# A change to a kernel

A Trainium2 kernel in raw Bass. Each change is traced through the code before it is run; then its result is given, and at the end why.

## The inputs

From the reference program:

~~~python
kernel_name = 'mk_lm_tower_d2_tok_ids512_r4_0073d5'
~~~

The reference program's inputs, by name, type and shape:

~~~text
x: int32 [2, 2048]
L0_tok_weight: float32 [8000, 128]
L0_attn_Wq: float32 [128, 128]
L0_attn_bq: float32 [128]
L0_attn_Wk: float32 [128, 128]
L0_attn_bk: float32 [128]
L0_attn_Wv: float32 [128, 128]
L0_attn_bv: float32 [128]
L0_attn_Wo: float32 [128, 128]
L0_attn_bo: float32 [128]
L0_ffn_Ins_tk: float32 [1, 16, 128]
L0_ffn_gate_w: float32 [128, 8]
L0_ffn_expert_w: float32 [8, 128, 128]
L0_ffn_expert_b: float32 [8, 128]
L0_ffn_gamma_w: float32 [8, 128]
L0_ffn_beta_w: float32 [8, 128, 128]
L0_ffn_rmod_w: float32 [128, 8]
L1_attn_qkv_w: float32 [384, 128]
L1_attn_qkv_b: float32 [384]
L1_attn_out_w: float32 [128, 128]
L1_attn_out_b: float32 [128]
L1_ffn_ln_g: float32 [128]
L1_ffn_ln_b: float32 [128]
L1_ffn_w_r: float32 [8, 128]
L1_ffn_b_r: float32 [8]
L1_ffn_W1: float32 [8, 128, 512]
L1_ffn_b1: float32 [8, 512]
L1_ffn_W2: float32 [8, 512, 128]
L1_ffn_b2: float32 [8, 128]
~~~

## The kernel

This version passes the check below. Parts that the changes do not touch are left out, as marked.

~~~python
from contextlib import ExitStack
import concourse.bass as bass
from concourse import mybir
ALU = mybir.AluOpType
ACT = mybir.ActivationFunctionType
AX = mybir.AxisListType
F32 = mybir.dt.float32
BF16 = mybir.dt.bfloat16
I32 = mybir.dt.int32
P = 128
BATCH = 2
SEQ = 2048
D = 128
HEADS = 8
DH = D // HEADS
TILES = BATCH * SEQ // P
BH = BATCH * HEADS
SEQ_TILES = SEQ // P
N = 512
CHUNKS = BATCH * SEQ // N
PER = N // P
E = 8
FF = 512
# ... lines 24 to 27 left out
ROWS = 2 * P
SORTED_TILES = (BEST * TOKENS - E) // ROWS + E
PER_PART = SORTED_TILES * ROWS // P
# ... lines 31 to 33 left out
PARTS = 3
Q_PART = (0, 0, 0, 1, 1, 2)
K_PART = (0, 1, 2, 0, 1, 0)
SLOTS = len(Q_PART)
SROWS = SLOTS * DH
MROW = SROWS
class Kit:
# ... lines 41 to 45 left out
    def lasting_sem(self, name):
        return self.ctx.enter_context(self.nc.semaphore(name))
    def sem(self, name):
        sem = self.nc.alloc_semaphore(name=name)
        self.phase.append(sem)
        return sem
    def end_phase(self):
        for sem in self.cleared:
            self.nc.release_semaphore(sem)
        for sem in self.phase:
            self.nc.gpsimd.sem_clear(sem)
        self.phase, self.cleared = [], self.phase
def gather(pool, k, ids_dram, table, h, ident, rows_in):
    pool.dma_start(k.ids[:, :], ids_dram[:, :]).then_inc(k.ids_in, 16)
    pool.memset(ident[:, :], 0.0).then_inc(k.blank, 1)
    pool.wait_ge(k.blank, 1)
    pool.affine_select(out=ident[:, :], in_=ident[:, :], compare_op=ALU.not_equal, fill=1.0,
                       base=0, pattern=[[-1, P]], channel_multiplier=1).then_inc(k.blank, 1)
    pool.wait_ge(k.ids_in, 16)
    for t in range(TILES):
        pool.indirect_dma_start(h[:, t, :], None, table[:, :],
# ... lines 67 to 79 stand in the diff
        def _(dve):
            if "vector" in at_start:
                at_start["vector"](dve)
            def moments_of(g):
                if rows_in is not None:
                    dve.wait_ge(rows_in[g], 16 * G)
                for t in range(g * G, g * G + G):
                    dve.bn_stats(stats[:, t, :], src[:, t, :]).then_inc(stats_done, 1)
                dve.wait_ge(stats_done, (g + 1) * G)
                for t in range(g * G, g * G + G):
                    dve.bn_aggr(mv[:, t, :], stats[:, t, :]).then_inc(moments, 1)
                dve.wait_ge(moments, (g + 1) * G)
                s = slice(g * G, g * G + G)
                dve.tensor_scalar(std[:, s], mv[:, s, 1], EPS, None, ALU.add).then_inc(var_ready, 1)
            def scales_of(g):
                s = slice(g * G, g * G + G)
                dve.wait_ge(std_ready, g + 1)
                dve.reciprocal(rstd[:, s], std[:, s]).then_inc(rstd_ready, 1)
                dve.wait_ge(rstd_ready, g + 1)
                dve.scalar_tensor_tensor(shift[:, s], mv[:, s, 0], -1.0, rstd[:, s], ALU.mult,
                                         ALU.mult).then_inc(shift_ready, 1)
            for g in range(groups):
                moments_of(g)
                if g:
                    scales_of(g - 1)
            scales_of(groups - 1)
        @block.gpsimd
# ... lines 107 to 150 stand in the diff
        @block.tensor
        def _(pe):
            for c in range(CHUNKS):
                x = xT[:, c * N:(c + 1) * N]
                if c >= 2:
                    pe.wait_ge(rest, 2 * (c - 1))
                for which in range(2):
                    pe.matmul(bank(c, which), w[:, which, :], x, start=True, stop=True).then_inc(made, 1)
                if c >= 2:
                    pe.wait_ge(v_taken, c - 1)
                for j in range(PER):
                    mm = pe.matmul(bank(c, 2)[:, j * P:(j + 1) * P], xT[:, c * N + j * P:c * N + (j + 1) * P],
                                   w[:, 2, :], start=True, stop=True)
                mm.then_inc(made, 1)
        @block.scalar
        def _(act):
# ... lines 167 to 173 stand in the diff
            first(0)
            for m in range(2 * CHUNKS):
                if m + 1 < 2 * CHUNKS:
                    first(m + 1)
                act.wait_ge(rest, m + 1)
                act.activation(part_ring[:, m % R, 1, :], rest_ring[:, m % R, :], ACT.Copy).then_inc(second_cut, 1)
        @block.vector
        def _(dve):
            def third(m):
                dve.wait_ge(second_cut, m + 1)
                dve.tensor_tensor(part_ring[:, m % R, 2, :], rest_ring[:, m % R, :], part_ring[:, m % R, 1, :],
                                  ALU.subtract).then_inc(third_cut, 1)
            for m in range(2 * CHUNKS):
                c, which = m // 2, m % 2
                dve.wait_ge(first_cut, m + 1)
                dve.scalar_tensor_tensor(rest_ring[:, m % R, :], bank(c, which), b[:, which:which + 1],
                                         part_ring[:, m % R, 0, :], ALU.add, ALU.subtract).then_inc(rest, 1)
                if m >= 1:
                    third(m - 1)
                if which == 1:
                    bi, t0 = c * PER // SEQ_TILES, c * PER % SEQ_TILES
                    dve.wait_ge(made, 3 * c + 3)
                    for j in range(PER):
                        vt = dve.tensor_tensor(
                            v_all[:, bi * HEADS:(bi + 1) * HEADS, t0 + j, :],
                            bank(c, 2)[:, j * P:(j + 1) * P].rearrange("p (h d) -> p h d", d=DH),
                            bv_row[:, :].rearrange("p (h d) -> p h d", d=DH), ALU.add)
                    vt.then_inc(v_taken, 1)
            third(2 * CHUNKS - 1)
        @block.sync
        def _(sp):
            for m in range(2 * CHUNKS):
                c, which = m // 2, m % 2
# ... lines 207 to 216 stand in the diff
    ST_LEAD = PV_LEAD + RING
    S_LEAD = ST_LEAD + G + 4
    NST, NS, SETS = 2, 4, 4
    ORDER = (("ST", 0), ("ST", 1), ("S", 0), ("S", 1), ("S", 2), ("S", 3), ("ST", 2), ("ST", 3))
    STEPS = SETS * G
# ... lines 222 to 228 stand in the diff
    st_ready, exp_done, pv_done = k.sem(tag + "st_ready"), k.sem(tag + "exp_done"), k.sem(tag + "pv_done")
    v_ready, o_copied, o_turned = k.sem(tag + "v_ready"), k.sem(tag + "o_copied"), k.sem(tag + "o_turned")
    o_rec, o_free, primed, h_done = k.sem(tag + "o_rec"), k.sem(tag + "o_free"), k.sem(tag + "primed"), k.sem(tag + "h_done")
    mx, negm, mrest, mparts, mturn, rec = k.mx, k.negm, k.mrest, k.mparts, k.mturn, k.rec
    heads = attn[:, :, :].rearrange("p (b t) (h d) -> p b t h d", b=BATCH, h=HEADS)
    class At:
        def __init__(self, i, tau, lead):
            self.s = tau + lead
            self.g = i * STEPS + self.s
            self.n = i * SETS + self.s // G
            self.in_head = self.s % G
    def rounds(eng, body):
        with eng.Fori(0, LOOPS) as i:
            body(i, False)
        body(LOOPS, True)
    def live(at, last, lead):
        return not last or at.s < STEPS
    def st_place(at, u):
        tail = at.g - (TOTAL - S_LEAD + ST_LEAD) if isinstance(at.g, int) else -1
        if tail < 0:
            return st_bank + u % NST, NST
        return st_bank + u, U if tail else (NST, NST, None, None)[u]
# ... lines 251 to 261 stand in the diff
                sp.wait_ge(m_out, (n + 1) * 16)
                rows = m_dram[s % 2].rearrange("(a t) (c r) -> c t a r", a=4, r=32)
# ... lines 264 to 272 stand in the diff
                    if not (last and j == SETS - 1):
# ... lines 274 to 287 stand in the diff
                q, key = at.in_head, u
                pe.matmul(banks[:, bank, :], q_st[0:SROWS, s, q * P:(q + 1) * P],
                          k_st[0:SROWS, s, key * N:(key + 1) * N], start=True, stop=True).then_inc(s_ready, 1)
            def scores_t(at, u):
                s = at.s // G % SETS
                if u == 0 and at.in_head == 0:
                    pe.wait_ge(mrow_in, (at.n + 1) * 16 * 4)
                bank, ago = st_place(at, u)
                if ago is None:
                    pe.wait_ge(s_used, TOTAL * U)
                elif not (isinstance(at.g, int) and at.g * U + u < ago):
                    pe.wait_ge(exp_done, at.g * U + (u - ago + 1))
                pe.matmul(banks[:, bank, :], k_st[0:MROW + PARTS, s, at.in_head * P:(at.in_head + 1) * P],
                          q_st[0:MROW + PARTS, s, u * N:(u + 1) * N], start=True, stop=True).then_inc(st_ready, 1)
            def values(at):
                two = at.s // G % 2
                if at.in_head == 0:
# ... lines 305 to 307 left out
                for u in range(U):
                    mm = pe.matmul(banks[32 * u:32 * u + 32, o_bank + two, :], v_st[:, two, at.in_head, :],
                                   probs[:, at.s % RING, u, :], start=at.in_head == 0, stop=at.in_head == G - 1)
                mm.then_inc(pv_done, 1)
            def turn(at):
                two = at.s // G % 2
                pe.wait_ge(o_copied, at.n + 1)
                for j in range(4):
                    mm = pe.transpose(banks[:, o_bank + two, j * P:(j + 1) * P], o_sb[:, two, j * P:(j + 1) * P], ident[:, :])
                mm.then_inc(o_turned, 1)
# ... lines 318 to 328 left out
            def body(i, last):
                for tau in range(STEPS):
                    fin, pv, st, s = (At(i, tau, lead) for lead in (0, PV_LEAD, ST_LEAD, S_LEAD))
# ... lines 332 to 338 left out
                    if fin.in_head == G - 1:
                        turn(fin)
            rounds(pe, body)
        @block.scalar
        def _(act):
            def exps(at):
                if not (isinstance(at.g, int) and at.g < RING):
                    act.wait_ge(pv_done, at.g - RING + 1)
                for u in range(U):
                    act.wait_ge(st_ready, at.g * U + u + 1)
                    act.activation(probs[:, at.s % RING, u, :], banks[:, st_place(at, u)[0], :], ACT.Exp,
                                   scale=scale).then_inc(exp_done, 1)
            def copy_out(at):
                two = at.s // G % 2
                act.wait_ge(pv_done, (at.n + 1) * G)
                act.activation(o_sb[:, two, :], banks[:, o_bank + two, :], ACT.Copy).then_inc(o_copied, 1)
            for g in range(ST_LEAD):
                exps(At(0, g, 0))
# ... lines 357 to 366 stand in the diff
            def maxima(at):
                two = at.s // G % 2
                for u in range(0, U, 2):
                    dve.wait_ge(s_ready, at.g * U + u + 2)
                    pair = banks[:, s_bank + u:s_bank + u + 2, :].rearrange("p b n -> p (b n)")
                    dve.tensor_reduce(mx[:, two, at.in_head, u // 2:u // 2 + 1], pair, AX.X, ALU.max).then_inc(s_used, 2)
            def head_maximum(at):
                two = at.s // G % 2
                dve.wait_ge(s_used, (at.n + 1) * G * U)
                dve.tensor_reduce(negm[:, two, :], mx[:, two, :, :], AX.X, ALU.max, negate=True).then_inc(mx_ready, 1)
            def turn_maximum(at):
                two = at.s // G % 2
                dve.wait_ge(m_cut, 3 * (at.n + 1))
                if not (isinstance(at.n, int) and at.n < 2):
                    dve.wait_ge(m_out, (at.n - 1) * 16)
                dve.transpose(mturn[:, two, :], mparts[:, two, :, :].rearrange("p c t -> p (c t)")).then_inc(m_turned, 1)
            def divide(at):
                two = at.s // G % 2
                dve.wait_ge(o_turned, at.n + 1)
                view = banks[:, o_bank + two, :].rearrange("p (j c r) -> p c j r", j=4, c=4)
                dve.reciprocal(rec[:, two, :, :], view[:, :, :, DH]).then_inc(o_rec, 1)
                dve.wait_ge(o_rec, at.n + 1)
                for c in range(4):
                    out = heads[:, bass.ds(at.n // HEADS, 1), 4 * c:4 * c + 4, bass.ds(at.n % HEADS, 1), :].rearrange(
# ... lines 391 to 396 left out
            dve.memset(k_st[MROW:MROW + PARTS, :, :], 1.0).then_inc(primed, 1)
# ... lines 398 to 404 left out
            def body(i, last):
                for tau in range(STEPS):
                    fin, s = At(i, tau, 0), At(i, tau, S_LEAD)
# ... lines 408 to 411 left out
                    before = At(i, tau, S_LEAD - 1)
# ... lines 413 to 418 left out
        def _(pool):
            def stage_v(n, two):
                src = v_all[:, bass.ds(n * SEQ_TILES, SEQ_TILES), :] if not isinstance(n, int) else \
                    v_all[:, n * SEQ_TILES:(n + 1) * SEQ_TILES, :]
                pool.wait_ge(h_done, 2)
                pool.tensor_copy(v_st[:, two, :, 0:DH], src).then_inc(v_ready, 1)
            def cut_maximum(n, two):
# ... lines 426 to 430 left out
                part = [mparts[:, two, p, 0:SEQ_TILES] for p in range(PARTS)]
                pool.tensor_tensor(part[0], negm[:, two, :], nothing, ALU.add).then_inc(m_cut, 1)
                pool.wait_ge(m_cut, 3 * n + 1)
                pool.tensor_tensor(mrest[:, two, :], negm[:, two, :], part[0], ALU.subtract).then_inc(m_cut2, 1)
                pool.wait_ge(m_cut2, n + 2)
                pool.tensor_tensor(part[1], mrest[:, two, :], nothing, ALU.add).then_inc(m_cut, 1)
                pool.wait_ge(m_cut, 3 * n + 2)
                pool.tensor_tensor(part[2], mrest[:, two, :], part[1], ALU.subtract).then_inc(m_cut, 1)
            pool.memset(v_st[:, :, :, :], 0.0).then_inc(h_done, 1)
            pool.wait_ge(h_done, 1)
            pool.memset(v_st[:, :, :, DH:DH + 1], 1.0).then_inc(h_done, 1)
            stage_v(0, 0)
            stage_v(1, 1)
            for c in range(CHUNKS):
                x = h[:, c * PER:(c + 1) * PER, :]
                pool.tensor_tensor(x, x, bo_row[:, :].unsqueeze(1).to_broadcast([P, PER, P]), ALU.add).then_inc(h_done, 1)
            cut_maximum(0, 0)
            def body(i, last):
                for j in range(SETS):
# ... lines 450 to 452 left out
                    if not (last and j >= SETS - 2):
                        pool.wait_ge(pv_done, (n + 1) * G)
                        stage_v(n + 2, j % 2)
            rounds(pool, body)
def project_out(nc, k, tag, attn, wo, h, banks, ident, turned_sb):
    turned, copied, made, added = k.sem(tag + "turned"), k.sem(tag + "copied"), k.sem(tag + "made"), k.sem(tag + "added")
    with nc.Block() as block:
        @block.tensor
        def _(pe):
            def turn(c):
                if c >= 2:
                    pe.wait_ge(copied, c - 1)
                for j in range(PER):
                    mm = pe.transpose(banks[:, c % 2, j * P:(j + 1) * P], attn[:, c * PER + j, :], ident[:, :])
                mm.then_inc(turned, 1)
            def mult(c):
                pe.wait_ge(copied, c + 1)
                if c >= 2:
                    pe.wait_ge(added, c - 1)
                for j in range(PER):
                    mm = pe.matmul(banks[:, 2 + c % 2, j * P:(j + 1) * P], turned_sb[:, c % 2, j * P:(j + 1) * P],
                                   wo, start=True, stop=True)
                mm.then_inc(made, 1)
            turn(0)
            for c in range(CHUNKS):
                if c + 1 < CHUNKS:
                    turn(c + 1)
                mult(c)
        @block.scalar
        def _(act):
            for c in range(CHUNKS):
                act.wait_ge(turned, c + 1)
                if c >= 2:
                    act.wait_ge(made, c - 1)
                act.activation(turned_sb[:, c % 2, :], banks[:, c % 2, :], ACT.Copy).then_inc(copied, 1)
        @block.vector
        def _(dve):
            for c in range(CHUNKS):
                dve.wait_ge(made, c + 1)
# ... lines 492 to 512 stand in the diff
                if c >= 2:
                    pe.wait_ge(copied, c - 1)
                for j in range(PER):
                    mm = pe.transpose(banks[0:E, 1 + c % 2, j * P:(j + 1) * P], weights[:, c * PER + j, :], ident[:, :])
                mm.then_inc(turned, 1)
        @block.scalar
        def _(act):
            act.wait_ge(shift_ready, 1)
            act.activation(ex, shifted, ACT.Exp).then_inc(ex_ready, 1)
            for c in range(CHUNKS if weights_t is not None else 0):
                act.wait_ge(turned, c + 1)
                act.activation(weights_t[:, c * N:(c + 1) * N], banks[0:E, 1 + c % 2, :], ACT.Copy).then_inc(copied, 1)
        @block.vector
        def _(dve):
            n = [0]
            def then(ins):
# ... lines 529 to 536 stand in the diff
            dve.tensor_scalar(pick, shifted, 0.0, None, ALU.is_ge).then_inc(shift_ready, 1)
            dve.wait_ge(shift_ready, 1)
            rank = k.rank[:, :].unsqueeze(1).to_broadcast([P, TILES, E])
            then(dve.tensor_tensor(score, pick, rank, ALU.mult))
            then(dve.tensor_reduce(top, score, AX.X, ALU.max))
            then(dve.tensor_tensor(sel1, score, wide(top), ALU.is_equal))
            then(dve.scalar_tensor_tensor(logits, sel1, -BIG, shifted, ALU.mult, ALU.add))
            then(dve.tensor_reduce(top, logits, AX.X, ALU.max))
            then(dve.tensor_tensor(pick, logits, wide(top), ALU.is_equal))
            then(dve.tensor_tensor(score, pick, rank, ALU.mult))
            then(dve.tensor_reduce(top, score, AX.X, ALU.max))
            then(dve.tensor_tensor(pick, score, wide(top), ALU.is_equal))
            then(dve.tensor_tensor(both, sel1, pick, ALU.add))
            dve.wait_ge(ex_ready, 1)
            then(dve.tensor_tensor(score, both, ex, ALU.mult))
            then(dve.tensor_reduce(den, ex if all_experts else score, AX.X, ALU.add))
            then(dve.reciprocal(top, den))
            dve.tensor_tensor(weights[:, :, :], score, wide(top), ALU.mult).then_inc(w_ready, 1)
        if blank_slots is not None:
            slots_dram, rows_sb = blank_slots
            zeroed = k.sem(tag + "zeroed")
            @block.gpsimd
            def _(pool):
                pool.memset(rows_sb[:, :, :], 0.0).then_inc(zeroed, 1)
                pool.wait_ge(zeroed, 1)
                pool.tensor_copy(rows_sb[:, :, D:D + 1], k.pad_dst.unsqueeze(2)).then_inc(zeroed, 1)
            @block.sync
            def _(sp):
                sp.wait_ge(zeroed, 2)
                sp.dma_start(slots_dram.rearrange("(p j) c -> p j c", p=P), rows_sb[:, :, :]).then_inc(k.slots_blank, 16)
def mixture_constants(k, ins, w16, expert_b, beta_w, banks, loaded):
    mean, mean_wide, mean_diag, sixteenth = k.ins_mean, k.mean_wide, k.mean_diag, k.sixteenth
    set_, mean_made, mean_out, wide_ready, made, done = (k.sem("c_" + s) for s in ("set", "mean", "mean_out", "wide", "made", "done"))
    def vector(dve):
# ... lines 571 to 580 left out
        dve.tensor_scalar(mean_wide[:, :], mean_wide[:, :], mean[:, :], None, ALU.mult).then_inc(wide_ready, 1)
        for e in range(E):
            dve.tensor_copy(mean_diag[:, e, e:e + 1], mean[:, :]).then_inc(wide_ready, 1)
        dve.wait_ge(made, 3)
        dve.tensor_copy(k.gamma_router[:, :], banks[:, 5, 0:2 * E]).then_inc(done, 1)
        dve.tensor_copy(k.gamma_col[:, :], banks[0:E, 6, 0:1]).then_inc(done, 1)
        dve.wait_ge(done, 2)
        dve.scalar_tensor_tensor(k.offsets[:, :], expert_b, k.gamma_col[:, :], banks[0:E, 7, 0:D],
                                 ALU.mult, ALU.add).then_inc(done, 1)
    def tensor(pe):
# ... lines 591 to 594 left out
        pe.matmul(banks[:, 5, 0:2 * E], mean_wide[:, :], w16, start=True, stop=True).then_inc(made, 1)
        pe.matmul(banks[0:E, 6, 0:1], w16[:, 0:E], mean[:, :], start=True, stop=True).then_inc(made, 1)
        for e in range(E):
            mm = pe.matmul(banks[0:E, 7, 0:D], mean_diag[:, e, :], beta_w[:, e, :], start=e == 0, stop=e == E - 1)
        mm.then_inc(made, 1)
    return {"vector": vector, "tensor": tensor}
def mix_linear(nc, k, xT, expert_w, comb, comb_t, offsets, h, banks, scaled_sb, half_sum):
    made, offset_made, off_done, taken = k.sem("l_made"), k.sem("l_offset"), k.sem("l_offdone"), k.sem("l_taken")
    cg_ready, scaled, paired, summed, added = (k.sem("l_" + s) for s in ("cg", "scaled", "paired", "summed", "added"))
    cg = k.route[:, 0, :, :]
    EH = E // 2
    SLOT = 3
    with nc.Block() as block:
        @block.tensor
        def _(pe):
            for t in range(TILES):
                if t % PER == 0:
# ... lines 612 to 614 left out
                    for j in range(PER):
                        mm = pe.matmul(banks[:, 6 + c % 2, j * P:(j + 1) * P], comb_t[:, (t + j) * P:(t + j + 1) * P],
                                       offsets, start=True, stop=True)
                    mm.then_inc(offset_made, 1)
                for half in range(2):
                    if t >= SLOT:
                        pe.wait_ge((taken, scaled)[half], (t - SLOT + 1) * EH)
                    pe.matmul(banks[:, 2 * (t % SLOT) + half, :], xT[:, t * P:(t + 1) * P],
                              expert_w[:, half * N:(half + 1) * N], start=True, stop=True).then_inc(made, 1)
        @block.scalar
        def _(act):
            act.wait_ge(cg_ready, 1)
            for t in range(TILES):
# ... lines 628 to 630 left out
                for e in range(EH):
                    act.activation(scaled_sb[:, t % 2, e, :], banks[:, 2 * (t % SLOT) + 1, e * D:(e + 1) * D], ACT.Copy,
                                   scale=cg[:, t, EH + e:EH + e + 1]).then_inc(scaled, 1)
        @block.gpsimd
        def _(pool):
# ... lines 636 to 645 left out
        def _(dve):
# ... lines 647 to 672 left out
        self.i, self.first, self.slot = i, first, first % 4
    def index(self, add=0):
        return self.i * 4 + (self.first + add)
    def use(self, add=0):
# ... lines 677 to 690 left out
def mix_mlp(nc, k, rows_sb, slots_dram, y_dram, experts, b2, gain, bias, gates, gates_t, y, h, out, banks, ident, bufs):
# ... lines 692 to 694 left out
    step, row_sums, counts_made = k.sem("m_step"), k.sem("m_row_sums"), k.sem("m_counts")
    experts_known, slots_known, doubled, sent = (k.sem("m_" + n) for n in ("experts", "slots", "doubled", "sent"))
    turned, gates_out, off_made, off_done = (k.sem("m_" + n) for n in ("g_turned", "g_out", "offset", "off_done"))
# ... lines 698 to 702 left out
    added, stored = k.sem("m_added"), k.sem("m_stored")
# ... lines 704 to 710 left out
    with nc.Block() as block:
        @block.vector
        def _(dve):
            n = [0]
            def then(ins):
                n[0] += 1
                ins.then_inc(step, 1)
                dve.wait_ge(step, n[0])
            row_sum, at, tiles, end = (k.small[:, i, :] for i in range(4))
# ... lines 720 to 765 left out
            def body(tile):
# ... lines 767 to 769 left out
                if ahead.known(SORTED_TILES):
                    if isinstance(tile.i, int):
                        rows = k.tile_expert[:, ahead.first:ahead.first + 1]
                    else:
                        rows = k.tile_expert[:, bass.ds(ahead.index(), 1)]
# ... lines 775 to 794 left out
        def _(pe):
# ... lines 796 to 798 left out
            def offsets(c):
# ... lines 800 to 802 left out
                for j in range(PER):
                    t = c * PER + j
                    mm = pe.matmul(banks[:, 4 + c % 2, j * P:(j + 1) * P], gates_t[:, t * P:(t + 1) * P], b2,
                                   start=True, stop=True)
                mm.then_inc(off_made, 1)
            for c in range(CHUNKS):
                if c >= 2:
                    pe.wait_ge(gates_out, c - 1)
                for j in range(PER):
                    mm = pe.transpose(banks[0:E, 2 + c % 2, j * P:(j + 1) * P], gates[:, c * PER + j, :], ident[:, :])
# ... lines 813 to 818 left out
            def turn(tile):
                pe.wait_ge(row_in[tile.slot], tile.use(1) * 16)
                for f in range(HALVES):
                    mm = pe.transpose(banks[:, tile.first % 2, f * P:(f + 1) * P], row_ring[:, tile.slot, f, 0:D], ident[:, :])
                mm.then_inc(z_turned, 1)
            def project_up(tile):
# ... lines 825 to 827 left out
                for f in range(FC):
                    mm = pe.matmul(banks[:, 2 + tile.first % 2 * 2 + f // 2, f % 2 * ROWS:(f % 2 + 1) * ROWS],
# ... lines 830 to 832 left out
            def project_down(tile):
# ... lines 834 to 837 left out
                for half in range(HALVES):
                    for f in range(FC):
                        mm = pe.matmul(banks[:, 6 + tile.first % 2, half * P:(half + 1) * P],
# ... lines 841 to 854 left out
        def _(act):
# ... lines 856 to 861 left out
            def body(tile):
                if tile.first >= 2:
                    act.wait_ge(down, tile.index(-1))
                for f in range(FC):
                    if f % 2 == 0:
                        act.wait_ge(up, tile.index() * (FC // 2) + (f // 2 + 1))
                    act.activation(hid[:, tile.first % 2, f, :],
                                   banks[:, 2 + tile.first % 2 * 2 + f // 2, f % 2 * ROWS:(f % 2 + 1) * ROWS], ACT.Gelu,
                                   bias=weight_ring[tile.slot][:, 2 * FF + f:2 * FF + f + 1]).then_inc(act_done, 1)
            sorted_tiles(act, body)
        @block.gpsimd
        def _(pool):
# ... lines 874 to 877 left out
            def weights_of(tile):
                rows = expert_rows[:, tile.slot:tile.slot + 1]
# ... lines 880 to 890 left out
            for t in range(TILES):
                for which in range(BEST):
                    pool.indirect_dma_start(slots_dram[:, :], bass.IndirectOffsetOnAxis(ap=slot_ids[:, which, t:t + 1], axis=0),
                                            rows_sb[:, which * TILES + t, :], None).then_inc(sent, 16)
            for c in range(CHUNKS):
                x = h[:, c * PER:(c + 1) * PER, :]
                pool.tensor_tensor(x, x, y[:, c * PER:(c + 1) * PER, :], ALU.add).then_inc(base, 1)
            def send_back(tile):
                pool.wait_ge(y_copied, tile.index(1) * 2)
                settle(1, tile)
                for half in range(HALVES):
                    pool.indirect_dma_start(y_dram[:, :], bass.IndirectOffsetOnAxis(ap=ids[:, tile.slot, half:half + 1], axis=0),
                                            y_ring[:, tile.slot, half * P:(half + 1) * P], None).then_inc(y_out[tile.slot], 16)
# ... lines 904 to 915 left out
        def _(sp):
            sp.wait_ge(sent, 16 * BEST * TILES)
            def body(tile):
                if tile.first >= 4:
                    sp.wait_ge(y_copied, tile.index(-3) * 2)
                if isinstance(tile.i, int):
                    rows = slot_rows[:, tile.first, :, :]
                else:
                    rows = slot_rows[:, bass.ds(tile.index(), 1), :, :].rearrange("p s f c -> p (s f) c")
                sp.dma_start(row_ring[:, tile.slot, :, :], rows).then_inc(row_in[tile.slot], 16)
            sorted_tiles(sp, body)
            for s in range(4):
                sp.wait_ge(y_out[s], 16 * HALVES * used(s))
            for g in range(TILES // FINAL):
                s = slice(g * FINAL, (g + 1) * FINAL)
                sp.dma_start(best_y[:, s, :], token_rows[:, 0, s, :]).then_inc(best_in[g], 16)
                sp.dma_start(second_y[:, s, :], token_rows[:, 1, s, :]).then_inc(second_in[g], 16)
            for g in range(TILES // FINAL):
                s = slice(g * FINAL, (g + 1) * FINAL)
                sp.wait_ge(added, 2 * (g + 1) * FINAL)
                sp.dma_start(tokens[:, s, :], h[:, s, :]).then_inc(stored, 16)
            sp.wait_ge(stored, 16 * (TILES // FINAL))
def program(nc, ids, table, attn_w, attn_b, bv, bo, ins, gate_w, expert_w, expert_b, gamma_rmod, beta_w,
            ln_gb, w_r, b_r, experts, b2, shape_consts, out):
    with ExitStack() as ctx:
        k = Kit(nc, ctx)
        h, y = k.sbuf("h", [P, TILES, D]), k.sbuf("y", [P, TILES, D])
        xT = k.sbuf("xT", [P, TILES * P])
        v_all, attn = k.sbuf("v_all", [P, BH * SEQ_TILES, DH]), k.sbuf("attn", [P, TILES, D])
        q_st, k_st = k.sbuf("q_st", [P, 4, SEQ], BF16), k.sbuf("k_st", [P, 4, SEQ], BF16)
        probs = k.sbuf("probs", [P, 2, 4, N])
        v_st, o_sb = k.sbuf("v_st", [P, 2, SEQ_TILES, 32]), k.sbuf("o_sb", [P, 2, N])
        ident = k.sbuf("ident", [P, P])
        k.stats, k.mv = k.sbuf("stats", [P, TILES, 6]), k.sbuf("mv", [P, TILES, 2])
        k.std, k.rstd, k.shift = (k.sbuf(name, [P, TILES]) for name in ("std", "rstd", "shift"))
        k.ids, k.ids_in, k.blank = k.sbuf("ids", [P, TILES], I32), k.lasting_sem("ids_in"), k.lasting_sem("blank")
# ... lines 952 to 956 left out
        k.route = k.sbuf("route", [P, 6, TILES, E])
        k.top, k.den, k.rank = k.sbuf("top", [P, TILES]), k.sbuf("den", [P, TILES]), k.sbuf("rank", [P, E])
        weights = k.sbuf("weights", [P, TILES, E])
        w_sb, b_sb = k.sbuf("w_sb", [P, 2, 4, D]), k.sbuf("b_sb", [P, 2, 2])
        bv_row, bo_row = k.sbuf("bv_row", [P, 2, D]), k.sbuf("bo_row", [P, 2, D])
        ins_sb, w16 = k.sbuf("ins_sb", [16, D]), k.sbuf("w16", [P, 2 * E])
        router = k.sbuf("router", [P, 2, E])
        eb_sb, br_row, b2_sb = k.sbuf("eb_sb", [E, D]), k.sbuf("br_row", [P, E]), k.sbuf("b2_sb", [E, D])
        ln_sb = k.sbuf("ln_sb", [P, 2])
        k.ins_mean, k.mean_wide, k.mean_diag = k.sbuf("ins_mean", [P, 1]), k.sbuf("mean_wide", [P, P]), k.sbuf("mean_diag", [P, E, E])
        k.sixteenth, k.gamma_router = k.sbuf("sixteenth", [16, 1]), k.sbuf("gamma_router", [P, 2 * E])
        k.gamma_col, k.offsets = k.sbuf("gamma_col", [E, 1]), k.sbuf("offsets", [E, D])
        ew_sb = k.sbuf("ew_sb", [P, E * D])
        rows_sb = k.sbuf("rows_sb", [P, PER_PART, D + 1])
        consts = k.sbuf("consts", [P, shape_consts.shape[1]])
        widths = (P, COUNT_STEPS, SORTED_TILES, 1, BEST * TILES, PER_PART)
        starts = [sum(widths[:i]) for i in range(len(widths))]
        k.lower, k.count_steps, k.tile_index, k.partition, k.token_dst, k.pad_dst = (
            consts[:, a:a + w] for a, w in zip(starts, widths))
        k.ones, k.small, k.over = k.sbuf("ones", [P, P]), k.sbuf("small", [P, 4, E]), k.sbuf("over", [P, E, COUNT_STEPS])
        k.past, k.tile_expert = k.sbuf("past", [P, SORTED_TILES, E - 1]), k.sbuf("tile_expert", [P, SORTED_TILES])
        k.expert_rows, k.slot_ids = k.sbuf("expert_rows", [P, 4], I32), k.sbuf("slot_ids", [P, BEST, TILES], I32)
        k.slot_of, k.gate_of = k.sbuf("slot_of", [P, BEST, TILES]), k.sbuf("gate_of", [P, BEST, TILES])
        k.dst_ids, k.slots_blank = k.sbuf("dst_ids", [P, 4, ROWS // P], I32), k.lasting_sem("slots_blank")
        banks = ctx.enter_context(nc.psum_tensor("banks", [P, 8, N], F32))
        m_dram = nc.dram_tensor("m_rows", [2, P, PARTS * 32], BF16).ap()
# ... lines 983 to 989 stand in the diff
        z = rows_sb[:, 0:TILES, 0:D]
        v_flat = v_all[:, :, :].rearrange("p t d -> p (t d)")
        q_f32, k_f32 = (st[:, :, :].rearrange("p s n -> p (s n)").bitcast(F32) for st in (q_st, k_st))
        early = [(ins_sb[:, :], ins), (w16[:, :], gamma_rmod), (eb_sb[:, :], expert_b), (beta_sb, beta_w),
                 (w_sb[:, :, :, :], attn_w), (b_sb[:, :, :], attn_b), (router[:, 0, :], gate_w)]
# ... lines 995 to 1000 stand in the diff
            for dst, src in early:
                sp.dma_start(dst, src).then_inc(early_in, 16)
            for dst, src in late:
                sp.dma_start(dst, src).then_inc(late_in, 16)
            sp.wait_ge(early_in, 16 * len(early))
            sp.wait_ge(late_in, 16 * len(late))
        start = mixture_constants(k, ins_sb[:, :], w16[:, :], eb_sb[:, :], beta_sb, banks, (early_in, 16 * len(early)))
# ... lines 1008 to 1029 stand in the diff
                           k_f32.rearrange("p (s e d) -> p s e d", e=2, d=D))
# ... lines 1031 to 1039 stand in the diff
        bufs = (weight_ring,
                v_flat[:, 2 * W_ROW:2 * W_ROW + 4 * R_ROW].rearrange("p (s f c) -> p s f c", s=4, c=D + 1),
                q_f32[:, 0:4 * ROWS].rearrange("p (s n) -> p s n", s=4),
                q_f32[:, 4 * ROWS:4 * ROWS + 2 * FC * ROWS].rearrange("p (s f n) -> p s f n", s=2, f=FC),
                q_f32[:, (4 + 2 * FC) * ROWS:(8 + 2 * FC) * ROWS].rearrange("p (s n) -> p s n", s=4),
                xT[:, :].rearrange("p (t d) -> p t d", d=D),
                probs[:, :, :, :].rearrange("p a b n -> p (a b n)").rearrange("p (t d) -> p t d", d=D))
        mix_mlp(nc, k, rows_sb, slots_dram, y_dram, experts, b2_sb[:, :], ln_sb[:, 0:1], ln_sb[:, 1:2], weights, wt, y, h, out, banks, ident, bufs)
def shape_consts(np):
    p = np.arange(P).reshape(P, 1)
    rows = lambda x: np.broadcast_to(x, (P, len(x)))
    parts = [p < np.arange(P), rows(ROWS * np.arange(COUNT_STEPS)), rows(np.arange(SORTED_TILES)), p,
             np.arange(BEST * TILES) * P + p, BEST * TOKENS + p * PER_PART + np.arange(PER_PART)]
    return np.concatenate([np.asarray(x, np.float32) for x in parts], axis=1)
def kernel(**inputs):
# ... lines 1055 to 1058 left out
    qkv = a["L1_attn_qkv_w"].reshape(HEADS, 3, DH, D).transpose(1, 3, 0, 2).reshape(3, D, D)
    qkv_b = a["L1_attn_qkv_b"].reshape(HEADS, 3, DH).transpose(1, 0, 2).reshape(3, D)
# ... lines 1061 to 1092 left out
~~~

## The check

Each version is built for the chip and then run in the instruction-level simulator with its race detector on. The run must end, and the outputs must be finite and agree with the reference within bounds. A version can fail by a data race, a semaphore race, a deadlock, NaN or inf, wrong values, a read of memory that it has not written, or a refusal by the build. The simulator fills memory that was never written with NaN and refuses most reads of bytes that still belong to an earlier tile. The race detector takes semaphore waits and drains, with what follows from them, as order. Queue order serves between TensorE's matmuls and transposes, except in the row-tile case below; on another engine it does not order a compute instruction's write after an earlier compute instruction's read, whatever the distance. It also counts as data races, when nothing orders them, two engines on one PSUM bank and 32-partition quadrant, reads included; two matmuls from different row tiles of one tiling mode into one bank and quadrant; and two Pool instructions in which different Q7 cores both read or both write the same 16 partitions, the cores being counted from each operand's start partition. A wait on an engine's compute instruction covers its earlier compute instructions. Most reads of SBUF or PSUM bytes last written under another tensor's name are refused, padding included.

## Change 1, to the kernel above

~~~diff
--- before.py
+++ after.py
@@ -67,13 +67,16 @@
                                 bass.IndirectOffsetOnAxis(ap=k.ids[:, t:t + 1], axis=0)).then_inc(rows_in[t // LN_GROUP], 16)
 LN_GROUP = 8
 def layer_norm(nc, k, tag, src, dst, banks, ident, xT=None, gain=None, bias=None, rows_in=None,
-               at_start=None):
+               at_start=None, router=None):
     G = LN_GROUP
     groups = TILES // G
     stats, mv, std, rstd, shift = k.stats, k.mv, k.std, k.rstd, k.shift
     stats_done, moments, var_ready = k.sem(tag + "stats"), k.sem(tag + "moments"), k.sem(tag + "var")
     std_ready, rstd_ready, shift_ready = k.sem(tag + "std"), k.sem(tag + "rstd"), k.sem(tag + "shift")
-    normed, turned, copied = k.sem(tag + "normed"), k.sem(tag + "turned"), k.sem(tag + "copied")
+    turned, copied = k.sem(tag + "turned"), k.sem(tag + "copied")
+    by_pool, by_act = k.sem(tag + "by_pool"), k.sem(tag + "by_act")
+    pool_tiles = [] if rows_in is not None else list(range(0, TILES, 2))
+    act_tiles = [t for t in range(TILES) if t not in pool_tiles]
     at_start = at_start or {}
     with nc.Block() as block:
         @block.vector
@@ -107,44 +110,71 @@
         def _(pool):
             if "gpsimd" in at_start:
                 at_start["gpsimd"](pool)
-            for g in range(groups):
-                pool.wait_ge(shift_ready, g + 1)
-                for t in range(g * G, g * G + G):
-                    pool.tensor_scalar(dst[:, t, :], src[:, t, :], rstd[:, t:t + 1], shift[:, t:t + 1],
-                                       ALU.mult, ALU.add).then_inc(normed, 1)
+            for t in pool_tiles:
+                pool.wait_ge(shift_ready, t // G + 1)
+                pool.tensor_scalar(dst[:, t, :], src[:, t, :], rstd[:, t:t + 1], shift[:, t:t + 1],
+                                   ALU.mult, ALU.add).then_inc(by_pool, 1)
         @block.scalar
         def _(act):
-            for g in range(groups):
+            def root(g):
                 s = slice(g * G, g * G + G)
                 act.wait_ge(var_ready, g + 1)
                 act.activation(std[:, s], std[:, s], ACT.Sqrt).then_inc(std_ready, 1)
-            for c in range(CHUNKS if xT is not None else 0):
-                act.wait_ge(turned, c + 1)
-                out = xT[:, c * N:(c + 1) * N]
-                if gain is None:
-                    act.activation(out, banks[:, c % 4, :], ACT.Copy).then_inc(copied, 1)
-                else:
-                    act.activation(out, banks[:, c % 4, :], ACT.Identity, bias=bias, scale=gain).then_inc(copied, 1)
+            def copies(g):
+                for c in range(g * G // PER, (g + 1) * G // PER if xT is not None else 0):
+                    act.wait_ge(turned, c + 1)
+                    out = xT[:, c * N:(c + 1) * N]
+                    if gain is None:
+                        act.activation(out, banks[:, c % 4, :], ACT.Copy).then_inc(copied, 1)
+                    else:
+                        act.activation(out, banks[:, c % 4, :], ACT.Identity, bias=bias, scale=gain).then_inc(copied, 1)
+            root(0)
+            for g in range(groups):
+                if g + 1 < groups:
+                    root(g + 1)
+                act.wait_ge(shift_ready, g + 1)
+                for t in act_tiles:
+                    if t // G == g:
+                        act.activation(dst[:, t, :], src[:, t, :], ACT.Identity, bias=shift[:, t:t + 1],
+                                       scale=rstd[:, t:t + 1]).then_inc(by_act, 1)
+                if g:
+                    copies(g - 1)
+            copies(groups - 1)
         @block.tensor
         def _(pe):
             if "tensor" in at_start:
                 at_start["tensor"](pe)
+            if rows_in is not None:
+                pe.wait_ge(k.blank, 2)
+            def logits(c):
+                pe.wait_ge(copied, c + 1)
+                for t in range(c * PER, (c + 1) * PER):
+                    pe.matmul(banks[:, 4, t * E:(t + 1) * E], xT[:, t * P:(t + 1) * P], router, start=True, stop=True)
             for c in range(CHUNKS if xT is not None else 0):
-                pe.wait_ge(normed, (c + 1) * PER)
+                for done, tiles in ((by_pool, pool_tiles), (by_act, act_tiles)):
+                    if tiles:
+                        pe.wait_ge(done, sum(t < (c + 1) * PER for t in tiles))
                 if c >= 4:
                     pe.wait_ge(copied, c - 3)
                 for j in range(PER):
                     mm = pe.transpose(banks[:, c % 4, j * P:(j + 1) * P], dst[:, c * PER + j, :], ident[:, :])
                 mm.then_inc(turned, 1)
+                if router is not None and c >= 2:
+                    logits(c - 2)
+            if router is not None:
+                logits(CHUNKS - 2)
+                logits(CHUNKS - 1)
         @block.sync
         def _(sp):
             if "sync" in at_start:
                 at_start["sync"](sp)
-def project_qkv(nc, k, tag, xT, w, b, bv_row, parts_dram, v_all, banks, part_ring, rest_ring):
+def project_qkv(nc, k, tag, xT, w, b, bv_row, parts_dram, v_all, banks, part_ring, rest_ring, load_stacks):
     R = 4
+    PER_BATCH = 2 * CHUNKS // BATCH
     made, first_cut, rest, second_cut = k.sem(tag + "made"), k.sem(tag + "cut1"), k.sem(tag + "rest"), k.sem(tag + "cut2")
     third_cut, v_taken = k.sem(tag + "cut3"), k.sem(tag + "v_taken")
-    stored = [k.sem(tag + f"stored{s}") for s in range(R)]
+    stored = k.parts_stored
+    assert CHUNKS // BATCH * 2 % R == 0
     def bank(c, which):
         return banks[:, (c % 2) * 3 + which, :]
     with nc.Block() as block:
@@ -167,7 +197,7 @@
             def first(m):
                 c, which = m // 2, m % 2
                 if m >= R:
-                    act.wait_ge(stored[m % R], 16 * (m // R))
+                    act.wait_ge(stored[(m - R) // PER_BATCH][m % R], 16 * ((m - R) % PER_BATCH // R + 1 + k.layer * (PER_BATCH // R)))
                 act.wait_ge(made, 3 * c + which + 1)
                 act.activation(part_ring[:, m % R, 0, :], bank(c, which), ACT.Identity,
                                bias=b[:, which:which + 1]).then_inc(first_cut, 1)
@@ -207,10 +237,19 @@
                 bi, col = c * N // SEQ, c * N % SEQ
                 sp.wait_ge(third_cut, m + 1)
                 sp.dma_start(parts_dram[which, :, bi * P:(bi + 1) * P, col:col + N].rearrange("s p n -> p s n"),
-                             part_ring[:, m % R, :, :]).then_inc(stored[m % R], 16)
-            for s in range(R):
-                sp.wait_ge(stored[s], 16 * (2 * CHUNKS // R))
-def attention(nc, k, tag, scale, parts_dram, q_st, k_st, v_all, v_st, probs, o_sb, attn, h, bo_row, banks, ident, m_dram):
+                             part_ring[:, m % R, :, :]).then_inc(stored[bi][m % R], 16)
+                if m == PER_BATCH + 3:
+                    for s in range(R):
+                        sp.wait_ge(stored[0][s], 16 * PER_BATCH // R * (k.layer + 1))
+                    load_stacks(sp, 0, 0)
+def stack_loader(k, parts_dram, q_st, k_st):
+    def load_stacks(sp, n, s):
+        for rows, order, which in ((q_st, Q_PART, 0), (k_st, K_PART, 1)):
+            for slot, part in enumerate(order):
+                sp.dma_start(rows[slot * DH:(slot + 1) * DH, s, :],
+                             parts_dram[which, part, bass.ds(n * DH, DH), :]).then_inc(k.stack_in[s], 16)
+    return load_stacks
+def attention(nc, k, tag, scale, parts_dram, q_st, k_st, v_all, v_st, probs, o_sb, attn, h, bo_row, banks, ident, m_dram, load_stacks):
     U = 4
     G = SEQ_TILES
     PV_LEAD, RING = 1, 2
@@ -222,7 +261,8 @@
     LOOPS = BH // SETS - 1
     TOTAL = BH * G
     st_bank, s_bank, o_bank = 0, NST, NST + NS
-    made = [k.sem(tag + f"stack_in{s}") for s in range(SETS)]
+    made = k.stack_in
+    before = k.layer * (BH // SETS)
     mrow_in, m_out = k.sem(tag + "mrow_in"), k.sem(tag + "m_out")
     s_ready, s_used, mx_ready = k.sem(tag + "s_ready"), k.sem(tag + "s_used"), k.sem(tag + "mx_ready")
     m_cut, m_cut2, m_turned = k.sem(tag + "m_cut"), k.sem(tag + "m_cut2"), k.sem(tag + "m_turned")
@@ -251,11 +291,6 @@
     with nc.Block() as block:
         @block.sync
         def _(sp):
-            def load(n, s):
-                for rows, order, which in ((q_st, Q_PART, 0), (k_st, K_PART, 1)):
-                    for slot, part in enumerate(order):
-                        sp.dma_start(rows[slot * DH:(slot + 1) * DH, s, :],
-                                     parts_dram[which, part, bass.ds(n * DH, DH), :]).then_inc(made[s], 16)
             def mrows(n, s):
                 sp.wait_ge(m_turned, n + 1)
                 sp.dma_start(m_dram[s % 2], mturn[:, s % 2, :]).then_inc(m_out, 16)
@@ -264,9 +299,11 @@
                 for a in range(4):
                     sp.dma_start(q_st[MROW:MROW + PARTS, s, :].rearrange("p (t a r) -> p t a r", a=4, r=32)[:, :, a, :],
                                  rows[:, 0:SEQ_TILES, a, :]).then_inc(mrow_in, 16)
-            for s in range(SETS):
-                load(s, s)
+            for s in range(1, SETS):
+                load_stacks(sp, s, s)
             mrows(0, 0)
+            for s in range(4):
+                sp.wait_ge(k.parts_stored[BATCH - 1][s], 16 * (k.layer + 1) * (2 * CHUNKS // BATCH // 4))
             def body(i, last):
                 for j in range(SETS):
                     n = i * SETS + j
@@ -274,14 +311,14 @@
                         mrows(n + 1, (j + 1) % SETS)
                     if not last:
                         sp.wait_ge(st_ready, (n + 1) * G * U)
-                        load(n + SETS, j)
+                        load_stacks(sp, n + SETS, j)
             rounds(sp, body)
         @block.tensor
         def _(pe):
             def scores(at, u):
                 s = at.s // G % SETS
                 if u == 0 and at.in_head == 0:
-                    pe.wait_ge(made[s], (at.n // SETS + 1 if isinstance(at.n, int) else at.n // SETS + 1) * 16 * 2 * SLOTS)
+                    pe.wait_ge(made[s], (at.n // SETS + (1 + before)) * 16 * 2 * SLOTS)
                 bank = s_bank + u % NS
                 if not (isinstance(at.g, int) and at.g * U + u < NS):
                     pe.wait_ge(s_used, at.g * U + (u - NS + 1))
@@ -357,10 +394,10 @@
             def body(i, last):
                 for tau in range(STEPS):
                     fin, st = At(i, tau, 0), At(i, tau, ST_LEAD)
+                    if fin.in_head == G - 1:
+                        copy_out(fin)
                     if live(st, last, ST_LEAD):
                         exps(st)
-                    if fin.in_head == G - 1:
-                        copy_out(fin)
             rounds(act, body)
         @block.vector
         def _(dve):
@@ -492,21 +529,17 @@
                 x = h[:, c * PER:(c + 1) * PER, :]
                 dve.tensor_tensor(x, banks[:, 2 + c % 2, :].rearrange("p (t d) -> p t d", t=PER), x,
                                   ALU.add).then_inc(added, 1)
-def route(nc, k, tag, xT, w_router, offset_row, all_experts, banks, weights, ident, weights_t, blank_slots=None):
+def route(nc, k, tag, offset_row, all_experts, banks, weights, ident, weights_t, blank_slots=None):
     logits, shifted, ex, pick, score, sel1 = (k.route[:, i, :, :] for i in range(6))
     both = logits
     top, den = k.top[:, :], k.den[:, :]
-    step, logit_ready, ex_ready = k.sem(tag + "step"), k.sem(tag + "logits"), k.sem(tag + "ex")
+    step, ex_ready = k.sem(tag + "step"), k.sem(tag + "ex")
     shift_ready, w_ready, turned, copied = k.sem(tag + "shift"), k.sem(tag + "w"), k.sem(tag + "turned"), k.sem(tag + "copied")
     def wide(x):
         return x.unsqueeze(2).to_broadcast([P, TILES, E])
     with nc.Block() as block:
         @block.tensor
         def _(pe):
-            for t in range(TILES):
-                mm = pe.matmul(banks[:, 0, t * E:(t + 1) * E], xT[:, t * P:(t + 1) * P], w_router,
-                               start=True, stop=True)
-            mm.then_inc(logit_ready, 1)
             if weights_t is not None:
                 pe.wait_ge(w_ready, 1)
             for c in range(CHUNKS if weights_t is not None else 0):
@@ -529,8 +562,7 @@
                 n[0] += 1
                 ins.then_inc(step, 1)
                 dve.wait_ge(step, n[0])
-            dve.wait_ge(logit_ready, 1)
-            then(dve.tensor_tensor(logits, banks[:, 0, 0:TILES * E].rearrange("p (t e) -> p t e", e=E),
+            then(dve.tensor_tensor(logits, banks[:, 4, 0:TILES * E].rearrange("p (t e) -> p t e", e=E),
                                    offset_row.unsqueeze(1).to_broadcast([P, TILES, E]), ALU.add))
             then(dve.tensor_reduce(top, logits, AX.X, ALU.max))
             then(dve.tensor_tensor(shifted, logits, wide(top), ALU.subtract))
@@ -983,7 +1015,9 @@
         parts_dram = nc.dram_tensor("qk_parts", [2, PARTS, BATCH * P, SEQ], BF16).ap()
         slots_dram = nc.dram_tensor("slots", [SORTED_TILES * ROWS, D + 1], F32).ap()
         y_dram = nc.dram_tensor("expert_rows_out", [BEST * TOKENS + SORTED_TILES * ROWS, D], F32).ap()
-        part_ring = k_st[:, 0:3, :].rearrange("p s n -> p (s n)").rearrange("p (r s n) -> p r s n", r=4, s=PARTS)
+        rows_flat = rows_sb[:, :, :].rearrange("p j c -> p (j c)")
+        part_ring = rows_flat[:, 0:4 * PARTS * N // 2].bitcast(BF16).rearrange("p (r s n) -> p r s n", r=4, s=PARTS)
+        load_stacks = stack_loader(k, parts_dram, q_st, k_st)
         rest_ring = probs[:, 0, :, :]
         beta_sb = probs[:, :, :, :].rearrange("p a b n -> p (a b n)")[:, 0:E * D].rearrange("p (e d) -> p e d", e=E)
         wt = attn[0:E, :, :].rearrange("p t d -> p (t d)")
@@ -995,6 +1029,8 @@
         early += [(row[:, l, :], b[l].partition_broadcast(P)) for row, b in ((bv_row, bv), (bo_row, bo)) for l in range(2)]
         late = [(router[:, 1, :], w_r), (b2_sb[:, :], b2), (br_row[:, :], b_r.partition_broadcast(P)), (ln_sb[:, :], ln_gb),
                 (ew_sb[:, :], expert_w), (consts[:, :], shape_consts)]
+        k.stack_in = [k.lasting_sem(f"stack_in{s}") for s in range(4)]
+        k.parts_stored = [[k.lasting_sem(f"parts_stored{b}_{s}") for s in range(4)] for b in range(BATCH)]
         early_in, late_in = k.lasting_sem("early_in"), k.lasting_sem("late_in")
         rows_in = [k.lasting_sem(f"rows_in{g}") for g in range(TILES // LN_GROUP)]
         def load(sp):
@@ -1008,22 +1044,23 @@
         start["sync"] = load
         start["gpsimd"] = lambda pool: gather(pool, k, ids, table, h, ident, rows_in)
         for l in range(2):
-            tag = f"a{l}_"
+            tag, k.layer = f"a{l}_", l
             layer_norm(nc, k, tag + "n", h, y, banks, ident, xT, rows_in=None if l else rows_in,
                        at_start=None if l else start)
             k.end_phase()
             project_qkv(nc, k, tag + "p", xT, w_sb[:, l], b_sb[:, l], bv_row[:, l], parts_dram,
-                        v_all[:, :, :].rearrange("p (b t) d -> p b t d", b=BH), banks, part_ring, rest_ring)
+                        v_all[:, :, :].rearrange("p (b t) d -> p b t d", b=BH), banks, part_ring, rest_ring,
+                        load_stacks)
             k.end_phase()
             attention(nc, k, tag, SCALES[l], parts_dram, q_st, k_st, v_all, v_st, probs, o_sb, attn, h,
-                      bo_row[:, l], banks, ident, m_dram)
+                      bo_row[:, l], banks, ident, m_dram, load_stacks)
             k.end_phase()
             project_out(nc, k, tag + "o", attn, w_sb[:, l, 3, :], h, banks, ident, o_sb)
             k.end_phase()
             if l == 0:
-                layer_norm(nc, k, "f0_n", h, y, banks, ident, xT)
+                layer_norm(nc, k, "f0_n", h, y, banks, ident, xT, router=router[:, 0, :])
                 k.end_phase()
-                route(nc, k, "f0_r", xT, router[:, 0, :], k.gamma_router[:, E:2 * E], True, banks, weights, ident, wt,
+                route(nc, k, "f0_r", k.gamma_router[:, E:2 * E], True, banks, weights, ident, wt,
                       blank_slots=(slots_dram, rows_sb))
                 k.end_phase()
                 mix_linear(nc, k, xT, ew_sb, weights, wt, k.offsets[:, :], h, banks, q_f32.rearrange("p (s e d) -> p s e d", e=PER, d=D),
@@ -1031,9 +1068,10 @@
                 k.end_phase()
         layer_norm(nc, k, "f1_n", h, y, banks, ident)
         k.end_phase()
-        layer_norm(nc, k, "f1_m", y, z, banks, ident, xT, gain=ln_sb[:, 0:1], bias=ln_sb[:, 1:2])
+        layer_norm(nc, k, "f1_m", y, z, banks, ident, xT, gain=ln_sb[:, 0:1], bias=ln_sb[:, 1:2],
+                   router=router[:, 1, :])
         k.end_phase()
-        route(nc, k, "f1_r", xT, router[:, 1, :], br_row[:, :], False, banks, weights, ident, None)
+        route(nc, k, "f1_r", br_row[:, :], False, banks, weights, ident, None)
         k.end_phase()
         W_ROW, R_ROW = experts.shape[1], ROWS // P * (D + 1)
         weight_ring = [flat[:, at:at + W_ROW] for flat in (v_flat, k_f32) for at in (0, W_ROW)]
~~~

### Trace

1. Hunks in order.
 - `layer_norm` signature gains `router`; `normed` becomes `by_pool`/`by_act`, with `pool_tiles` (even tiles, or none when `rows_in` is given) and `act_tiles`.
 - ScalarE normalises its tiles between roots and copies. TensorE gains `wait_ge(k.blank, 2)` and `logits` into bank 4.
 - `project_qkv` uses lasting `k.parts_stored[b][s]`, drops its final waits, and loads stack 0 at `m == PER_BATCH + 3`.
 - `stack_loader` replaces `load`; `attention` uses lasting `k.stack_in` with offset `before`, and waits for batch 1 stores after `mrows(0, 0)`.
 - `copy_out` moves ahead of `exps`.
 - `route` loses its logit matmuls and `logit_ready`, and reads bank 4.
 - `part_ring` moves from `k_st` to `rows_sb`. The call sites follow.

2. Layer norm counts. TILES = 32, G = 8, groups = 4, PER = 4, CHUNKS = 8. With pool tiles even, the PE wait at c = 0 is 2 on each semaphore; at c = 3 it is 8 and 8; at c = 7 it is 16 and 16, the full totals. With `rows_in`, `by_act` is 4, 16, 32. Both producers issue in ascending tile order, so each count names the right tiles.

3. Can the new ScalarE order deadlock with TensorE? ScalarE: root 0, root 1, norms 0; root 2, norms 1, copies 0 (chunks 0, 1); root 3, norms 2, copies 1; norms 3, copies 2; copies 3. DVE runs moments 0, moments 1, scales 0, moments 2, scales 1, so root 1 needs nothing that ScalarE has yet to give.
 TensorE at c = 2 needs norms 1, which precede copies 0; then `logits(0)` waits for copied 1, and copies 0 needs turned 2, already issued. At c = 4 it needs norms 2 and copied 1, then `logits(2)` needs copied 3, from copies 1, whose turned 4 came at c = 3. At c = 7, `logits(5)` needs copied 6 from copies 2; turned 8 precedes it, so copies 3 frees `logits(6)` and `logits(7)`. No cycle.

4. Operands and order in the first norm. ScalarE takes `scale=rstd[:, t:t+1]` and `bias=shift[:, t:t+1]`, [P,1] SBUF operands, which the Trainium skill allows for ACTIVATE. `shift_ready` comes after the reciprocal and after DVE's `rows_in` wait (8 × 16 = 128), so gathered `h` is covered. `ident` used to reach TensorE through Pool's `normed`; now `k.blank` 2, from `affine_select`, covers it.

5. Bank 4. `logits` writes 32 × 8 = 256 columns with `start=True` on disjoint columns, so the cleared written bits harm nothing. Transposes use banks 0 to 3; `mixture_constants` uses 4 to 7, but only in the first norm, which has no `router`. DVE reads bank 4 only in the next Block. Is that ordered without `logit_ready`? The passing code hands the last `xT` copies from ScalarE to `project_qkv`'s TensorE across the same boundary with no semaphore wait, so the Block end drains and joins engines. For f1 the route's PE body is now empty, as was the norm's PE body with `xT=None`.

6. `project_qkv` numbers. PER_BATCH = 8, R = 4. Layer 0: m = 4 waits `stored[0][0]` ≥ 16; m = 8 waits ≥ 32; m = 12 waits `stored[1][0]` ≥ 16. Layer 1: 48, 64, then `stored[1]` 48. Each slot gets two stores per batch, so totals are 32 and 64. The second store on a semaphore is issued only after `third_cut`, which follows `first` that waited for the earlier one; early partial increments therefore cannot fill the wait. At m = 11 SP waits 32 × (layer + 1) on `stored[0]`: all m = 0 to 7 stores have been issued by then.

7. Does stack 0's load collide? It reads `parts_dram` rows 0:16 while batch 1 stores write rows 128:256: disjoint. It writes `q_st`/`k_st` rows 0:96 of stack 0; `part_ring` is no longer there. Layer 1's earlier users (`q_f32`, `k_f32` in `mix_linear`) ended Blocks ago. Attention loads 1 to 3 are batch 0, after SP's own earlier wait. Loads of heads 4 and up come after the batch 1 wait, 16·(layer+1)·2 = 32 or 64.

8. `stack_in`: 12 DMAs × 16 = 192 per load, four loads per stack per layer. Layer 1's first wait is 5 × 192 = 960; the last is 8 × 192 = 1536. A later load on a stack follows `st_ready`, hence PE's wait. DVE's local `before` in its `body` does not alter the outer name read by `scores`.

9. `copy_out` first: at tau = 15 it waits pv_done 16. The previous `exps(17)` already waited pv_done 17 − 2 + 1 = 16, so no new blocking. In the last loop at tau = 63 it needs 256, and `values` of g = 255 runs at tau = 62 from exps finished at tau = 60. `o_sb` reuse remains behind pv_done, which follows PE's older `turn`.

10. `rows_sb` as ring. SORTED_TILES = 39, PER_PART = 78, so 78 × 129 = 10062 fp32 per partition; the ring takes 3072, giving 6144 bf16 = 4·3·512. It is the same tensor, so no name changes. Layer 0's last stores are waited on by SP in attention before route's memset of `rows_sb`.

11. In layer 1, does ScalarE overwrite `rows_sb` while route 0's `slots_dram` DMA still reads it? No printed line between waits on `k.slots_blank`. The earlier code already wrote `z` into the same bytes at f1_m, so some order existed before that. The printed norm, `project_qkv` and `project_out` hold no such wait, and an unconditional one in `attention` would hang layer 0. The remaining places are left-out `mix_linear` lines or the Block end, both before layer 1's `project_qkv`. The deciding line is not printed; an ordering that came only through later SP DMAs would leave this open.

12. Weighing: counts, banks and semaphores all agree. The riskiest new access is the layer 1 `part_ring` write over the slot-blanking DMA, closed only by inference. The next, stack 0's early load, is closed by `sp.wait_ge(stored[0][s], 16 * PER_BATCH // R * (k.layer + 1))`. The forecast is a pass; a data race on `rows_sb` is the main alternative.

Verdict before the run: it passes the check (chance of passing: 75 in 100).

### Result

The version failed with a data race.

~~~text
RaceCondition: Single-core race (core 0)
WRITE(rows_sb) without proper synchronization with prior op READ(rows_sb) that updates slots_blank to 16, but this WRITE only waited on slots_blank >= 0. The prior op is SDMA packets on HWDGE queue of SP (qSPDynamicHW) engines 0,1,2,3,4,5,6,7,8,9,10,11,12,13,14,15 (#305 on engine 0).
Prior Instruction I-8969 :  SP DMACopy wait:S[f0_rzeroed]>=2 out=[dt.float32@slots_set:[[10062, 128], [1, 10062]]] in=[dt.float32@rows_sb_set:[[10062, 128], [1, 10062]]] queue=qSPDynamicHW mode=Copy oob_is_err=True cce_op=AluOpType.bypass single_packet=False ant_dge_precooked=True  update:S[slots_blank]+=16
Current Instruction I-10236 : ACT Activation wait:S[a1_pmade]>=1 out=[dt.bfloat16@rows_sb_set:[[20124, 128], [1, 512]]] in=[dt.float32@banks_set:[[4096, 128], [1, 512]], dt.float32@b_sb_set+2:[[4, 128], [1, 1]], 1, 0] func=ActivationFunctionType.Identity  update:S[a1_pcut1]++1
~~~

## Trying a fix

Step 11 names this pair. The READ(rows_sb) is route 0's SP DMA I-8969, updating slots_blank to 16; the WRITE is I-10236, layer 1's first(0), waiting only a1_pmade>=1, hence slots_blank >= 0. ScalarE needs slots_blank >= 16 in layer 1 only; DVE's part 2 inherits it through second_cut.

~~~diff
--- before.py
+++ after.py
@@ -202,4 +202,6 @@
                 act.activation(part_ring[:, m % R, 0, :], bank(c, which), ACT.Identity,
                                bias=b[:, which:which + 1]).then_inc(first_cut, 1)
+            if k.layer:
+                act.wait_ge(k.slots_blank, 16)
             first(0)
             for m in range(2 * CHUNKS):
~~~

All ring writes now follow the DMA's full count: parts 0 and 1 in ScalarE's program after the wait, part 2 through second_cut. The printed code gives slots_blank one increment of 16, in layer 0, and the semaphore is lasting, so the guarded wait can end. The remaining risk is a second fault that the early stop hid, such as a left-out use of rows_sb or the early stack 0 load; a pass is likely. Chance of passing: 85 in 100.

The patched version passed the check.

The run confirms that ScalarE's missing wait was the whole of what the check refused; the patched version was not run on a chip. The patch cures the fault. In layer 1 it gives up only the overlap of the first ring write with a slot-blanking DMA still in flight, and keeps the rest of the change. A wait on the full 16 after the DMA in `route`'s SP body would also serve, but would hold that Block open.

## Why change 1 failed

The deciding rule is from the Trainium skill: a DMA's own semaphore shows it finished only at the full count. The run shows that neither the Block ends nor left-out lines supplied that order before the ring's first write.

Before the change the ring lay in `k_st`, and the next printed writer of `rows_sb` was `z` at `f1_m`. It was likely protected by layer 1's awaited `parts_dram` stores on the same SP queue: within one ring, a later packet's write comes after an earlier packet's read.

The hazard is real on a chip: scratch could reach the blank slots and their destination column. The DMA moves about 5.2 MB, near 14 µs by the skill's fit, with `mix_linear` and a norm in between, so actual harm is unclear (not run).

The trace in hindsight. Step 11 asked the right question, then closed it wrongly. It held that "some order existed before that" and placed it in "left-out `mix_linear` lines or the Block end, both before layer 1's `project_qkv`". A third place was in print: the old final `sp.wait_ge(stored[s], 16 * (2 * CHUNKS // R))` and ScalarE's own `stored` waits, all later than `first(0)`. Order gained there would reach `f1_m` but not the ring's new first write. The step's last clause touched this and did not follow it.

The Block end, which in step 5 joins engine instructions, was offered as one possible cover for a DMA still in flight. The lasting `k.slots_blank`, signalled in `route` with no wait in that SP body, suggested otherwise.

Step 12 then forecast a pass with its riskiest access "closed only by inference". The numbers in steps 2, 6, 8, 9 and 10 recount correctly.

To carry over. When a scratch view moves onto a buffer that a DMA issued by SP reads, find the wait that orders a compute engine's new first write after that DMA's reads: one on its own full count, or one on the full count of later DMAs that follow it in every ring it used. For such a DMA, order that protected a later writer, or a Block end, does not stand in for it.
